# Router bias as a three-part bf16 matmul over 80 rows, with the output store moved from the sync queue to the scalar queue

A Trainium2 kernel in raw Bass, reviewed for correctness before it was run.

## The reference

~~~python
import numpy as np
import jax
import jax.numpy as jnp
def _softmax(x, axis=-1):
    return jax.nn.softmax(x, axis=axis)
def _gelu(x):
    return jax.nn.gelu(x, approximate=True)
def _silu(x):
    return jax.nn.silu(x)
def _sigmoid(x):
    return jax.nn.sigmoid(x)
def _layernorm(x, axis=-1, eps=1e-05):
    m = jnp.mean(x, axis=axis, keepdims=True)
    v = jnp.var(x, axis=axis, keepdims=True)
    return (x - m) / jnp.sqrt(v + eps)
def _scatter_add(tgt, idx, src, axis=0):
    return tgt.at[idx].add(src)
def _segment_sum(src, seg, n):
    return jax.ops.segment_sum(src, seg, n)
kernel_name = 'mk_seq_preln_d1_jaxref_r8_752ed8'
def setup_inputs(seed: int=0):
    np.random.seed(seed)
    _w = jnp.asarray
    def _L0_attn_setup():
        import jax, jax.numpy as jnp
        import numpy as np
        B, L, D, F = (4, 512, 128, 64)
        def _reference_tuple_inner(x, W_spec, W_decay, b_decay, freqs, W_out):
            Bb, Ll, _ = x.shape
            nf = freqs.shape[0]
            decay = jax.nn.sigmoid(jnp.einsum('bld,df->blf', x, W_decay) + b_decay)
            omega = freqs * 0.1
            rot = jnp.cos(omega) + 1j * jnp.sin(omega)
            spectral = jnp.einsum('bld,df->blf', x, W_spec)
            u = (spectral[..., :nf] + 1j * spectral[..., nf:]).astype(jnp.complex64)
            a = decay.astype(jnp.complex64) * rot
            def step(h, au):
                a_t, u_t = au
                h = a_t * h + u_t
                return (h, h)
            h0 = jnp.zeros((Bb, nf), dtype=jnp.complex64)
            a_t = jnp.transpose(a, (1, 0, 2))
            u_t = jnp.transpose(u, (1, 0, 2))
            h_final, hs = jax.lax.scan(step, h0, (a_t, u_t))
            hs = jnp.transpose(hs, (1, 0, 2))
            y = jnp.concatenate([hs.real, hs.imag], axis=-1)
            out = jnp.einsum('blf,fd->bld', y, W_out)
            return (out, (h_final.real, h_final.imag))
        key = jax.random.key(seed)
        ks = jax.random.split(key, 6)
        scale = 1.0 / np.sqrt(D)
        return {'x': jax.random.normal(ks[0], (B, L, D), dtype=jnp.float32), 'W_spec': jax.random.normal(ks[1], (D, 2 * F), dtype=jnp.float32) * scale, 'W_decay': jax.random.normal(ks[2], (D, F), dtype=jnp.float32) * scale, 'b_decay': jax.random.normal(ks[3], (F,), dtype=jnp.float32) * 0.02, 'freqs': jax.random.normal(ks[4], (F,), dtype=jnp.float32), 'W_out': jax.random.normal(ks[5], (2 * F, D), dtype=jnp.float32) * (1.0 / np.sqrt(2 * F))}
    _L0_attn_in = _L0_attn_setup()
    def _L0_ffn_setup():
        import jax, jax.numpy as jnp
        import numpy as np
        H = 8
        KD = 128
        TOPK = 8
        NUM_KEYS = 32
        N_EXPERTS = NUM_KEYS * NUM_KEYS
        N_DIM = 128
        BN_EPS = 1e-05
        def gelu_new(x):
            c = jnp.sqrt(jnp.asarray(2.0 / jnp.pi, x.dtype))
            return 0.5 * x * (1.0 + jnp.tanh(c * (x + 0.044715 * x * x * x)))
        key = jax.random.key(seed)
        ks = jax.random.split(key, 5)
        b, s = (2, 128)
        x = jax.random.normal(ks[0], (b, s, N_DIM), dtype=jnp.float32)
        w_q = jax.random.normal(ks[1], (N_DIM, 2 * H * KD), dtype=jnp.float32) * 0.02
        bn_gamma = jnp.ones((2 * H * KD,), dtype=jnp.float32)
        bn_beta = jnp.zeros((2 * H * KD,), dtype=jnp.float32)
        keys = jax.random.normal(ks[2], (H, NUM_KEYS, 2, KD), dtype=jnp.float32) * 0.02
        down_embed = jax.random.normal(ks[3], (N_EXPERTS, N_DIM), dtype=jnp.float32) * 0.02
        up_embed = jax.random.normal(ks[4], (N_EXPERTS, N_DIM), dtype=jnp.float32) * 0.02
        return {'x': x, 'w_q': w_q, 'bn_gamma': bn_gamma, 'bn_beta': bn_beta, 'keys': keys, 'down_embed': down_embed, 'up_embed': up_embed}
    _L0_ffn_in = _L0_ffn_setup()
    _d = {'L0_attn_x': _L0_attn_in['x'], 'L0_attn_W_spec': _L0_attn_in['W_spec'], 'L0_attn_W_decay': _L0_attn_in['W_decay'], 'L0_attn_b_decay': _L0_attn_in['b_decay'], 'L0_attn_freqs': _L0_attn_in['freqs'], 'L0_attn_W_out': _L0_attn_in['W_out'], 'L0_ffn_w_q': _L0_ffn_in['w_q'], 'L0_ffn_bn_gamma': _L0_ffn_in['bn_gamma'], 'L0_ffn_bn_beta': _L0_ffn_in['bn_beta'], 'L0_ffn_keys': _L0_ffn_in['keys'], 'L0_ffn_down_embed': _L0_ffn_in['down_embed'], 'L0_ffn_up_embed': _L0_ffn_in['up_embed']}
    _x0 = _d['L0_attn_x']
    _d['L0_attn_x'] = jax.random.normal(jax.random.fold_in(jax.random.key(seed), 1), (8, 512, 128), dtype=_x0.dtype)
    del _x0
    return _d
def reference(L0_attn_x, L0_attn_W_spec, L0_attn_W_decay, L0_attn_b_decay, L0_attn_freqs, L0_attn_W_out, L0_ffn_w_q, L0_ffn_bn_gamma, L0_ffn_bn_beta, L0_ffn_keys, L0_ffn_down_embed, L0_ffn_up_embed):
    def _L0_attn_ref(x, W_spec, W_decay, b_decay, freqs, W_out):
        import jax, jax.numpy as jnp
        import numpy as np
        B, L, D, F = (4, 512, 128, 64)
        def _reference_tuple_inner(x, W_spec, W_decay, b_decay, freqs, W_out):
            Bb, Ll, _ = x.shape
            nf = freqs.shape[0]
            decay = jax.nn.sigmoid(jnp.einsum('bld,df->blf', x, W_decay) + b_decay)
            omega = freqs * 0.1
            rot = jnp.cos(omega) + 1j * jnp.sin(omega)
            spectral = jnp.einsum('bld,df->blf', x, W_spec)
            u = (spectral[..., :nf] + 1j * spectral[..., nf:]).astype(jnp.complex64)
            a = decay.astype(jnp.complex64) * rot
            def step(h, au):
                a_t, u_t = au
                h = a_t * h + u_t
                return (h, h)
            h0 = jnp.zeros((Bb, nf), dtype=jnp.complex64)
            a_t = jnp.transpose(a, (1, 0, 2))
            u_t = jnp.transpose(u, (1, 0, 2))
            h_final, hs = jax.lax.scan(step, h0, (a_t, u_t))
            hs = jnp.transpose(hs, (1, 0, 2))
            y = jnp.concatenate([hs.real, hs.imag], axis=-1)
            out = jnp.einsum('blf,fd->bld', y, W_out)
            return (out, (h_final.real, h_final.imag))
        return _reference_tuple_inner(x, W_spec, W_decay, b_decay, freqs, W_out)[0]
    def _L0_ffn_ref(x, w_q, bn_gamma, bn_beta, keys, down_embed, up_embed):
        import jax, jax.numpy as jnp
        import numpy as np
        H = 8
        KD = 128
        TOPK = 8
        NUM_KEYS = 32
        N_EXPERTS = NUM_KEYS * NUM_KEYS
        N_DIM = 128
        BN_EPS = 1e-05
        def gelu_new(x):
            c = jnp.sqrt(jnp.asarray(2.0 / jnp.pi, x.dtype))
            return 0.5 * x * (1.0 + jnp.tanh(c * (x + 0.044715 * x * x * x)))
        b, n, d = x.shape
        q = jnp.einsum('bnd,de->bne', x, w_q)
        mean = jnp.mean(q, axis=(0, 1))
        var = jnp.var(q, axis=(0, 1))
        q = (q - mean) * jax.lax.rsqrt(var + BN_EPS) * bn_gamma + bn_beta
        q = q.reshape(b, n, 2, H, KD).transpose(2, 0, 1, 3, 4)
        sim = jnp.einsum('pbnhd,hkpd->pbnhk', q, keys)
        sx, ix = jax.lax.top_k(sim[0], TOPK)
        sy, iy = jax.lax.top_k(sim[1], TOPK)
        all_scores = (sx[..., :, None] + sy[..., None, :]).reshape(b, n, H, TOPK * TOPK)
        all_indices = (ix[..., :, None] * NUM_KEYS + iy[..., None, :]).reshape(b, n, H, TOPK * TOPK)
        scores, pk = jax.lax.top_k(all_scores, TOPK)
        indices = jnp.take_along_axis(all_indices, pk, axis=-1)
        wd = down_embed[indices]
        wu = up_embed[indices]
        h = jnp.einsum('bnd,bnhkd->bnhk', x, wd)
        h = gelu_new(h)
        h = jax.nn.softmax(scores, axis=-1) * h
        out = jnp.einsum('bnhk,bnhkd->bnd', h, wu)
        return out
    x = L0_attn_x
    x = x + _L0_attn_ref(_layernorm(x, axis=-1), L0_attn_W_spec, L0_attn_W_decay, L0_attn_b_decay, L0_attn_freqs, L0_attn_W_out)
    x = x + _L0_ffn_ref(_layernorm(x, axis=-1), L0_ffn_w_q, L0_ffn_bn_gamma, L0_ffn_bn_beta, L0_ffn_keys, L0_ffn_down_embed, L0_ffn_up_embed)
    return x
_drawn_inputs = setup_inputs
def setup_inputs(seed=0):
    import zlib
    import numpy as np
    out = dict(_drawn_inputs(seed))
    spreads = {'L0_ffn_bn_gamma': (1.0, 0.6), 'L0_ffn_bn_beta': (0.0, 0.8)}
    factors = {'L0_attn_b_decay': 8.0,
     'L0_ffn_w_q': 8.0,
     'L0_ffn_keys': 8.0,
     'L0_ffn_down_embed': 8.0,
     'L0_ffn_up_embed': 8.0}
    for name, (base, spread) in spreads.items():
        noise = np.random.default_rng([zlib.crc32(name.encode()), seed]).standard_normal(out[name].shape)
        drawn = base * np.exp(spread * noise) if base else spread * noise
        out[name] = jnp.asarray(drawn.astype(out[name].dtype))
    for name, factor in factors.items():
        out[name] = (out[name] * factor).astype(out[name].dtype)
    return out
~~~

## The kernel before

This version passed the check below.

Parts that the change does not touch are left out, as marked.

~~~python
from contextlib import ExitStack
import math
import concourse.bass as bass
from concourse import mybir
ALU = mybir.AluOpType
ACT = mybir.ActivationFunctionType
AX = mybir.AxisListType
F32 = mybir.dt.float32
F16 = mybir.dt.float16
U32 = mybir.dt.uint32
P = 128
D = 128
SEQ = 512
GROUPS = 8
TILES = SEQ // P
NTOK = GROUPS * SEQ
F = 64
H = 8
KD = 128
NK = 32
TOP = 8
HF = 2 * H
LO = 8
CH = TILES * H
COLS = SEQ // 2
EPS = 1e-5
ROUND = 1.5 * 2.0 ** 23
COARSE = 1.5 * 2.0 ** 10
WSCALE = 2.0 ** 14
PAIRS = [(a, b) for a in range(TOP) for b in range(TOP) if (a + 1) * (b + 1) <= TOP]
NP = len(PAIRS)
AROWS = ((0, 1, 8), (1, 2, 4), (2, 4, 2), (4, 8, 1))
def wait(eng, sem, value):
    if isinstance(value, int) and value <= 0:
        return
    eng.wait_ge(sem, value)
class Chain:
    def __init__(self, eng, sem):
# ... lines 39 to 50 left out
def touch(dve, sem, value, cell):
    wait(dve, sem, value)
    dve.memset(cell, 0.0)
def steps(eng, nstages, body):
    first = nstages - 1 + (nstages - 1) % 2
    last = GROUPS - GROUPS % 2
    for s in range(first):
        body(s, s % 2)
    with eng.Fori(first // 2, last // 2) as i:
        for q in range(2):
            body(i * 2 + q, q)
    for s in range(last, GROUPS + nstages - 1):
        body(s, s % 2)
def active(s, lag):
    return not isinstance(s, int) or 0 <= s - lag < GROUPS
def build(nc, x, w_spec, w_decay, b_decay, freqs, w_out, w_q, bn_gamma, bn_beta, keys, down, up, out):
    with ExitStack() as whole:
        def sb(name, shape, dt=F32, ctx=whole):
            return ctx.enter_context(nc.sbuf_tensor(name, shape, dt))
        def sem(name):
            return whole.enter_context(nc.semaphore(name))
        banks = [whole.enter_context(nc.psum_tensor(f"bank{i}", [P, 512], F32)) for i in range(8)]
        x_sb = sb("x_sb", [P, NTOK])
        xn2T_all = sb("xn2T_all", [P, NTOK])
        ident = sb("ident", [P, P])
        ones = sb("ones", [P, P])
        eps_row = sb("eps_row", [P, TILES])
        downT = sb("downT", [P, LO, P])
        up_sb = sb("up_sb", [P, LO, D])
        fold_M = sb("fold_M", [P, HF * NK])
        fold_b = sb("fold_b", [HF, HF * NK])
        own_block = sb("own_block", [HF, HF * NK])
        ident_w = sb("ident_w", [P, P])
        xs = sb("xs", [P, 2, SEQ])
        idle = sb("idle", [1, 2 * (TILES + 3)])
        half_pow = sb("half_pow", [P, 16])
        xs_in = [sem("xs_in0"), sem("xs_in1")]
        xr = x.rearrange("b (c p) d -> p (b c) d", p=P)
        with ExitStack() as ctx:
            def a(name, shape, dt=F32):
                return sb(name, shape, dt, ctx)
            wq_sb = a("wq_sb", [P, HF * KD])
            keys_sb = a("keys_sb", [P, 2, 2, KD])
            down_sb = a("down_sb", [P, LO, D])
            gb_sb = a("gb_sb", [2 * HF, KD])
            wspec = a("wspec", [P, 2 * F])
            wswap = a("wswap", [P, 2 * F])
# ... lines 98 to 119 left out
            gsin = a("gsin", [P, 2, SEQ])
            st2 = a("st2", [P, 2, TILES, 6])
            mv2 = a("mv2", [P, 2, TILES, 2])
            ve1 = a("ve1", [P, 2, TILES])
            ve2 = a("ve2", [P, 2, TILES])
            rs2 = a("rs2", [P, 2, TILES])
            xn2 = a("xn2", [P, 2, TILES, D + 1])
            zeros = a("zeros", [P, D + 1])
            wqT = a("wqT", [P, HF, P])
            keysT = a("keysT", [P, HF, NK])
            gbT = a("gbT", [P, 2 * HF])
            gram = a("gram", [P, P + 1])
            prod = a("prod", [P, HF, P])
            stat = a("stat", [P, 7, HF])
            normA = a("normA", [P, HF])
            normB = a("normB", [P, HF])
            keysA = a("keysA", [P, HF, NK])
            x_first, x_rest, f_in, w_in, w_late = sem("x_first"), sem("x_rest"), sem("f_in"), sem("w_in"), sem("w_late")
            consts, tables, table_step, sines = sem("consts"), sem("tables"), sem("table_step"), sem("sines")
            aggr1, rstd1, xn1_done = sem("aggr1"), sem("rstd1"), sem("xn1_done")
            xn1_psum, xn1T_done, spec_mm, decay_mm = sem("xn1_psum"), sem("xn1T_done"), sem("spec_mm"), sem("decay_mm")
            decay_done, rotated, pin_done, scanned = sem("decay_done"), sem("rotated"), sem("pin_done"), sem("scanned")
            rot_out, rot_out2, out_mm, x1_done = sem("rot_out"), sem("rot_out2"), sem("out_mm"), sem("x1_done")
            aggr2, rstd2, xn2_done = sem("aggr2"), sem("rstd2"), sem("xn2_done")
            xn2_psum, xn2T_done, gram_done = sem("xn2_psum"), sem("xn2T_done"), sem("gram_done")
            pool_chain, dve_chain = sem("pool_chain"), sem("dve_chain")
            late_mm, late_ev = sem("late_mm"), sem("late_ev")
            tp1, spec_u, spec_s, dec_p, out_p, tp2, gram_p = banks[:7]
            late_p = banks[7], tp1
            with nc.Block() as block:
                @block.sync
                def _(sp):
                    sp.dma_start(x_sb[:, 0:2 * SEQ].rearrange("p (t d) -> p t d", d=D), xr[:, 0:2 * TILES, :]).then_inc(x_first, 16)
                    for dst, src in ((wspec[:, :], w_spec), (wswap[:, 0:F], w_spec[:, F:2 * F]),
                                     (wswap[:, F:2 * F], w_spec[:, 0:F]), (wout[:, :], w_out),
                                     (woutsw[0:F, :], w_out[F:2 * F, :]), (woutsw[F:P, :], w_out[0:F, :])):
                        sp.dma_start(dst, src).then_inc(w_in, 16)
                    sp.dma_start(x_sb[:, 2 * SEQ:].rearrange("p (t d) -> p t d", d=D), xr[:, 2 * TILES:, :]).then_inc(x_rest, 16)
                    for dst, src in ((gb_sb[0:HF, :], bn_gamma.rearrange("(j k) -> j k", k=KD)),
                                     (gb_sb[HF:2 * HF, :], bn_beta.rearrange("(j k) -> j k", k=KD)),
# ... lines 160 to 162 left out
                                     (wq_sb[:, :], w_q)):
                        sp.dma_start(dst, src).then_inc(w_late, 16)
                TABLE_STEPS = 13
                LATE, LATE_FIRST = 9, 5
                W_FREQ, W_IN, W_LATE = 16 * 2, 16 * 10, 16 * 6
                @block.gpsimd
                def _(pool):
                    pool.memset(half_pow[:, :], -0.5)
                    pool.memset(eps_row[:, :], EPS)
                    pool.iota(pos_t[:, :], pattern=[[1, SEQ]], base=0, channel_multiplier=0,
                              allow_small_or_imprecise_dtypes=True).then_inc(tables, 1)
                    pool.memset(zeros[:, :], 0.0)
                    pool.memset(ones[:, :], 1.0)
                    pool.memset(xn2[:, :, :, D:D + 1], 1.0).then_inc(consts, 1)
                    pool.wait_ge(consts, 1)
                    pool.affine_select(out=ident[:, :], in_=zeros[:, 0:P], compare_op=ALU.not_equal, fill=1.0,
                                       base=0, pattern=[[-1, P]], channel_multiplier=1).then_inc(consts, 1)
                    pool.affine_select(out=ident_w[:, :], in_=zeros[:, 0:P], compare_op=ALU.not_equal, fill=WSCALE,
                                       base=0, pattern=[[-1, P]], channel_multiplier=1)
                    ob_ = own_block[:, :].rearrange("p (j k) -> p j k", k=NK)
                    pool.affine_select(out=ob_, in_=ones[0:HF, 0:1].unsqueeze(2).to_broadcast([HF, HF, NK]), compare_op=ALU.is_equal,
                                       fill=0.0, base=0, pattern=[[-1, HF], [0, NK]], channel_multiplier=1)
                    def body(s, q):
                        g, g1, g2, r = s, s - 1, s - 2, 1 - q
                        if active(s, 0):
                            wait(pool, aggr1, g + 1)
                            chain.wait(chain.done(pool.tensor_tensor(ve1[:, q, :], mv1[:, q, :, 1], eps_row[:, :], ALU.add)))
                            pool.tensor_tensor(rs1[:, q, :], ve1[:, q, :], half_pow[:, 0:TILES], ALU.pow).then_inc(rstd1, 1)
                        if active(s, 2):
                            wait(pool, aggr2, g2 + 1)
                            chain.wait(chain.done(pool.tensor_tensor(ve2[:, q, :], mv2[:, q, :, 1], eps_row[:, :], ALU.add)))
                            pool.tensor_tensor(rs2[:, q, :], ve2[:, q, :], half_pow[:, 0:TILES], ALU.pow).then_inc(rstd2, 1)
                        if active(s, 1):
                            wait(pool, rotated, g1 + 1)
                            wait(pool, scanned, g1 - 1)
                            pool.tensor_tensor(pin[:, r, :], rot1[:, r, :], rot2[:, r, :], ALU.add).then_inc(pin_done, 1)
                        if active(s, 1):
                            if isinstance(s, int) and s == 1:
                                pool.wait_ge(sines, 2)
                            wait(pool, scanned, g1 + 1)
                            wait(pool, out_mm, g1 - 1)
                            pool.tensor_tensor(gcos[:, r, :], state[:, r, :], cosT[:, :], ALU.mult).then_inc(rot_out, 1)
                        chain.restart()
                    chain = Chain(pool, pool_chain)
                    steps(pool, 3, body)
                @block.scalar
                def _(act):
# ... lines 210 to 215 left out
                    def late_copies(n0, n1):
                        for n in range(n0, n1):
# ... lines 218 to 221 left out
                            elif n < 6:
                                dst = keysT[:, (n - 4) * H:(n - 3) * H, :]
                                src = bank[:, 0:H * NK].rearrange("p (h k) -> p h k", k=NK)
                            elif n < 8:
                                dst, src = downT[:, 4 * (n - 6):4 * (n - 5), :], bank[:, :].rearrange("p (j d) -> p j d", d=P)
                            else:
                                dst, src = gbT[:, :], bank[:, 0:2 * HF]
                            act.copy(dst, src).then_inc(late_ev, 1)
                    def body(s, q):
                        g, g1, g2, r = s, s - 1, s - 2, 1 - q
                        if isinstance(s, int) and s == 1:
# ... lines 233 to 236 left out
                        if active(s, 1):
                            wait(act, decay_mm, g1 + 1)
                            wait(act, scanned, g1 - 1)
                            act.activation(decay[:, r, :], dec_p[:, :], ACT.Sigmoid, bias=bdec[:, 0:1]).then_inc(decay_done, 1)
                        if active(s, 0):
                            wait(act, xn1_psum, g + 1)
# ... lines 243 to 247 left out
                        if active(s, 2):
                            wait(act, xn2_psum, g2 + 1)
                            act.copy(xn2T_all[:, bass.ds(g2 * SEQ, SEQ)], tp2[:, :]).then_inc(xn2T_done, 1)
                    steps(act, 3, body)
                @block.vector
                def _(dve):
                    done = [0]
                    def then(ins):
                        ins.then_inc(table_step, 1)
                        done[0] += 1
# ... lines 258 to 260 left out
                    def rotation_tables():
# ... lines 262 to 277 left out
                        assert done[0] == TABLE_STEPS
                    def body(s, q):
                        g, g1, g2, r = s, s - 1, s - 2, 1 - q
                        def tile(group, c):
# ... lines 282 to 293 left out
                        if active(s, 2):
                            wait(dve, out_mm, g2 + 1)
                            dve.tensor_tensor(x_sb[:, bass.ds(g2 * SEQ, SEQ)], out_p[:, :],
                                              x_sb[:, bass.ds(g2 * SEQ, SEQ)], ALU.add).then_inc(x1_done, 1)
                            touch(dve, x1_done, g2 + 1, idle[:, 2 * TILES + q:2 * TILES + q + 1])
                            for c in range(TILES):
# ... lines 300 to 306 left out
                        if active(s, 1):
                            wait(dve, spec_mm, g1 + 1)
                            wait(dve, pin_done, g1 - 1)
                            dve.tensor_tensor(rot1[:, r, :], spec_u[:, :], cosT[:, :], ALU.mult)
                            dve.tensor_tensor(rot2[:, r, :], spec_s[:, :], sinT[:, :], ALU.mult).then_inc(rotated, 1)
                        if active(s, 2):
                            wait(dve, rstd2, g2 + 1)
# ... lines 314 to 326 left out
                        if active(s, 1):
# ... lines 328 to 331 left out
                            dve.tensor_tensor_scan(out=state[:, r, :], data0=decay[:, r, :], data1=pin[:, r, :],
                                                   initial=0.0, op0=ALU.mult, op1=ALU.add).then_inc(scanned, 1)
                            wait(dve, scanned, g1 + 1)
                            dve.tensor_tensor(gsin[:, r, :], state[:, r, :], sinT[:, :], ALU.mult).then_inc(rot_out2, 1)
                        chain.restart()
                    chain = Chain(dve, dve_chain)
                    steps(dve, 3, body)
                @block.tensor
                def _(pe):
                    pe.wait_ge(consts, 2)
                    pe.matmul(gram_p[:, 0:P + 1], zeros[:, 0:P], zeros[:, :], start=True, stop=False)
                    def late_transposes(n0, n1):
                        for n in range(n0, n1):
# ... lines 345 to 358 left out
                            m.then_inc(late_mm, 1)
                    def body(s, q):
                        g, g1, g2, r = s, s - 1, s - 2, 1 - q
                        if isinstance(s, int) and s == GROUPS + 1:
                            late_transposes(LATE_FIRST, LATE)
                        if active(s, 2):
# ... lines 365 to 367 left out
                            for c in range(TILES):
                                pe.matmul(out_p[:, c * D:(c + 1) * D], gcos[:, q, c * P:(c + 1) * P], wout[:, :], start=True, stop=False)
                                m = pe.matmul(out_p[:, c * D:(c + 1) * D], gsin[:, q, c * P:(c + 1) * P], woutsw[:, :], start=False, stop=True)
                            m.then_inc(out_mm, 1)
                        if active(s, 1):
                            if isinstance(s, int) and s == 1:
                                pe.wait_ge(w_in, W_IN)
                            wait(pe, xn1T_done, g1 + 1)
                            wait(pe, rotated, g1)
                            pe.matmul(spec_u[:, :], wspec[:, :], xn1T[:, r, :], start=True, stop=True)
                            pe.matmul(spec_s[:, :], wswap[:, :], xn1T[:, r, :], start=True, stop=True).then_inc(spec_mm, 1)
                            wait(pe, decay_done, g1)
                            pe.matmul(dec_p[:, :], wdec[:, :], xn1T[:, r, :], start=True, stop=True).then_inc(decay_mm, 1)
                        if active(s, 0):
                            wait(pe, xn1_done, g + 1)
# ... lines 383 to 385 left out
                            m.then_inc(xn1_psum, 1)
                        if isinstance(s, int) and s == GROUPS:
                            pe.wait_ge(w_late, W_LATE)
                            late_transposes(0, LATE_FIRST)
                        if active(s, 2):
                            wait(pe, xn2_done, g2 + 1)
                            for c in range(TILES):
                                pe.matmul(gram_p[:, 0:P + 1], xn2[:, q, c, 0:D], xn2[:, q, c, :], start=False, stop=False)
                            wait(pe, xn2T_done, g2)
                            for c in range(TILES):
                                m = pe.transpose(tp2[:, c * P:(c + 1) * P], xn2[:, q, c, 0:D], ident[:, :])
                            m.then_inc(xn2_psum, 1)
                    steps(pe, 3, body)
                    pe.matmul(gram_p[:, 0:P + 1], zeros[:, 0:P], zeros[:, :], start=False, stop=True).then_inc(gram_done, 1)
            fold_t, fold_rs, fold_m, fold_b1, fold_ev = (sem("fold_t"), sem("fold_rs"), sem("fold_m"), sem("fold_b1"),
                                                         sem("fold_ev"))
            fold = sem("fold")
            PER = 3
            SETS = [(b, range(b * PER, min((b + 1) * PER, HF))) for b in range((HF + PER - 1) // PER)]
            with nc.Block() as block:
                @block.sync
                def _(sp):
                    sp.wait_ge(xn2T_done, GROUPS)
                    for q in range(2):
                        sp.dma_start(xs[:, q, :], xn2T_all[:, q * SEQ:(q + 1) * SEQ]).then_inc(xs_in[q], 16)
                @block.vector
                def _(dve):
                    done = [0]
                    def then(ins):
                        ins.then_inc(fold, 1)
                        done[0] += 1
                        dve.wait_ge(fold, done[0])
                    dve.wait_ge(gram_done, 1)
                    then(dve.tensor_scalar(gram[:, :], gram_p[:, 0:P + 1], 1.0 / NTOK, None, ALU.mult))
                    for b, js in SETS:
                        dve.wait_ge(fold_t, b + 1)
                        t = banks[b][:, 0:len(js) * (P + 1)].rearrange("p (j d) -> p j d", d=P + 1)
                        dve.tensor_tensor(prod[:, js[0]:js[-1] + 1, :], t[:, :, 0:P], wqT[:, js[0]:js[-1] + 1, :], ALU.mult)
                        ins = dve.tensor_copy(stat[:, 0, js[0]:js[-1] + 1], t[:, :, P])
                    then(ins)
                    then(dve.tensor_reduce(stat[:, 1, :], prod[:, :, :], AX.X, ALU.add))
                    then(dve.tensor_tensor(stat[:, 2, :], stat[:, 0, :], stat[:, 0, :], ALU.mult))
                    then(dve.tensor_tensor(stat[:, 3, :], stat[:, 1, :], stat[:, 2, :], ALU.subtract))
                    then(dve.tensor_scalar(stat[:, 4, :], stat[:, 3, :], 0.0, EPS, ALU.max, ALU.add))
                    dve.wait_ge(fold_rs, 1)
                    then(dve.tensor_tensor(normA[:, :], stat[:, 5, :], gbT[:, 0:HF], ALU.mult))
                    dve.tensor_tensor(keysA[:, :, :], keysT[:, :, :], normA[:, :].unsqueeze(2).to_broadcast([P, HF, NK]),
                                      ALU.mult).then_inc(fold, 1)
                    done[0] += 1
                    then(dve.tensor_tensor(stat[:, 6, :], stat[:, 0, :], normA[:, :], ALU.mult))
                    then(dve.tensor_tensor(normB[:, :], gbT[:, HF:2 * HF], stat[:, 6, :], ALU.subtract))
                    assert done[0] == 10
                    dve.wait_ge(fold_b1, 1)
                    dve.tensor_tensor(fold_b[:, :], banks[6][0:HF, :], own_block[:, :], ALU.mult).then_inc(fold_ev, 1)
                @block.gpsimd
                def _(pool):
                    pool.wait_ge(fold, 6)
                    pool.tensor_tensor(stat[:, 5, :], stat[:, 4, :], half_pow[:, :], ALU.pow).then_inc(fold_rs, 1)
                @block.tensor
                def _(pe):
                    pe.wait_ge(fold, 1)
                    for b, js in SETS:
                        for k, j in enumerate(js):
                            m = pe.matmul(banks[b][:, k * (P + 1):(k + 1) * (P + 1)], wq_sb[:, j * KD:(j + 1) * KD], gram[:, :],
                                          start=True, stop=True)
                        m.then_inc(fold_t, 1)
                    pe.wait_ge(fold, 8)
                    for j in range(HF):
                        m = pe.matmul(banks[5][:, j * NK:(j + 1) * NK], wqT[:, j, :], keysA[:, j, :], start=True, stop=True)
                    m.then_inc(fold_m, 1)
                    pe.wait_ge(fold, 10)
                    pe.matmul(banks[6][0:HF, :], normB[:, :], keysT[:, :, :].rearrange("p j k -> p (j k)"), start=True, stop=True).then_inc(fold_b1, 1)
                @block.scalar
                def _(act):
                    act.wait_ge(fold_m, 1)
                    act.copy(fold_M[:, :], banks[5][:, :]).then_inc(fold_ev, 1)
        with ExitStack() as ctx:
            def a(name, shape, dt=F32):
                return sb(name, shape, dt, ctx)
            RC, CC = 8, 2
            RS, CS = P // RC, 2 * LO // CC
            MID = (LO - 1) / 2.0
            sim = a("sim", [P, TILES, HF, NK])
            best = a("best", [P, 2, CH, TOP])
            bidx = a("bidx", [P, 2, CH, TOP], U32)
            idx = a("idx", [P, 2, 2, CH, TOP])
            cand = a("cand", [P, CH, NP])
# ... lines 473 to 491 left out
            X = a("X", [P, P, COLS], F16)
# ... lines 493 to 495 left out
            wsb = a("wsb", [P, LO, SEQ])
            ob = a("ob", [P, 2, SEQ])
            simp, gp, wp, slot_p, up_p = banks[0:2], banks[2:4], banks[4:6], banks[6], banks[7]
            out_sent = [sem("out_sent0"), sem("out_sent1")]
            sim_mm = [sem(f"sim_mm{c}") for c in range(TILES)]
            sim_ev = [sem(f"sim_ev{c}") for c in range(TILES)]
            g_mm, g_ev, w_mm, w_ev, wg_done, up_mm = sem("g_mm"), sem("g_ev"), sem("w_mm"), sem("w_ev"), sem("wg_done"), sem("up_mm")
            axis_top, gap_done, exp_done, w_done = sem("axis_top"), sem("gap_done"), sem("exp_done"), sem("w_done")
            e_done, slots_mm, slots_ev, idx_done = sem("e_done"), sem("slots_mm"), sem("slots_ev"), sem("idx_done")
            act_chain = sem("act_chain")
            built, fin = sem("built"), sem("fin")
            NB = 8
            TB = COLS // NB
            half_ready = sem("half_ready")
            with nc.Block() as block:
                @block.sync
                def _(sp):
                    def body(s, q):
                        if not isinstance(s, int) or 2 <= s < GROUPS:
                            wait(sp, sim_mm[TILES - 1], s - 1)
                            sp.dma_start(xs[:, q, :], xn2T_all[:, bass.ds(s * SEQ, SEQ)]).then_inc(xs_in[q], 16)
                        if active(s, 2):
                            wait(sp, fin, s - 2 + 1)
                            sp.dma_start(out[bass.ds(s - 2, 1)].rearrange("b (c p) d -> p (b c) d", p=P),
                                         ob[:, q, :].rearrange("p (c d) -> p c d", d=D)).then_inc(out_sent[q], 16)
                    steps(sp, 3, body)
                    for q in range(2):
                        sp.wait_ge(out_sent[q], 16 * GROUPS // 2)
                @block.tensor
                def _(pe):
                    pe.wait_ge(fold_ev, 2)
                    def body(s, q):
                        g, g1, g2 = s, s - 1, s - 2
                        if active(s, 0):
                            pe.wait_ge(xs_in[q], xs_count(s, q))
                            for c in range(TILES):
                                wait(pe, sim_ev[(c + 2) % TILES], g + 1 if c >= 2 else g)
                                pe.matmul(simp[c % 2][:, :], xs[:, q, c * P:(c + 1) * P], fold_M[:, :], start=True, stop=False)
                                pe.matmul(simp[c % 2][:, :], ones[0:HF, :], fold_b[:, :], start=False, stop=True).then_inc(sim_mm[c], 1)
                        if active(s, 2):
                            for l in range(LO):
                                wait(pe, g_ev, g2 * LO + max(l - 1, 0))
                                pe.matmul(gp[l % 2][:, :], downT[:, l, :], xn2T_all[:, bass.ds(g2 * SEQ, SEQ)],
                                          start=True, stop=True).then_inc(g_mm, 1)
                            wait(pe, built, g2 + 1)
                            for b in range(NB):
                                wait(pe, w_ev, g2 * NB + max(b - 1, 0))
                                for t in range(b * TB, (b + 1) * TB):
                                    o = wp[b % 2][:, (t % TB) * 2 * LO:(t % TB + 1) * 2 * LO]
                                    pe.matmul(o, X[:, :, t], Yhi[:, :, t], start=True, stop=False)
                                    m = pe.matmul(o, X[:, :, t], Ylo[:, :, t], start=False, stop=True)
                                m.then_inc(w_mm, 1)
                        if active(s, 1):
                            wait(pe, e_done, g1 + 1)
# ... lines 550 to 556 left out
                        if active(s, 2):
                            wait(pe, fin, g2)
                            for c in range(TILES):
                                wait(pe, wg_done, g2 * TILES + c + 1)
                                pe.matmul(up_p[:, c * D:(c + 1) * D], ident_w[:, :], x_sb[:, bass.ds(g2 * SEQ + c * P, P)],
                                          start=True, stop=False)
                                for l in range(LO):
                                    m = pe.matmul(up_p[:, c * D:(c + 1) * D], wsb[:, l, c * P:(c + 1) * P], up_sb[:, l, :],
                                                  start=False, stop=(l == LO - 1))
                            m.then_inc(up_mm, 1)
                    def xs_count(s, q):
                        return (s - q) * 8 + 16
                    steps(pe, 3, body)
                @block.scalar
                def _(act):
                    chain = Chain(act, act_chain)
                    def body(s, q):
                        g, g1, g2 = s, s - 1, s - 2
                        if active(s, 0):
                            for c in range(TILES):
                                wait(act, sim_mm[c], g + 1)
                                wait(act, axis_top, g)
                                act.copy(sim[:, c, :, :], simp[c % 2][:, :].rearrange("p (j k) -> p j k", k=NK)).then_inc(sim_ev[c], 1)
                        if active(s, 2):
                            wait(act, wg_done, g2 * TILES)
# ... lines 582 to 591 left out
                        if active(s, 1):
                            E_, W_ = slot_p[:, 0:COLS], slot_p[:, COLS:2 * COLS]
                            wait(act, slots_mm, g1 + 1)
                            wait(act, built, g1)
                            rounded = chain.done(act.activation(sl[:, 0, :], E_, ACT.Identity, bias=round_up[:, 0:1], scale=1.0 / LO))
                            act.activation(sl[:, 1, :], E_, ACT.Identity, bias=half_off[:, 0:1])
                            act.copy(whi[:, :], W_)
                            act.copy(sl[:, 2, :], W_)
                            chain.wait(rounded)
                            for j in range(RC):
                                ins = act.activation(rowid[:, j, :], sl[:, 0, :], ACT.Identity, bias=unrow[:, j:j + 1])
                            ins.then_inc(slots_ev, 1)
                        if active(s, 0):
                            wait(act, axis_top, g + 1)
                            wait(act, e_done, g - 1)
                            act.activation(idx[:, q, 0, :, :], bidx[:, 0, :, :], ACT.Copy, scale=float(NK))
                            act.activation(idx[:, q, 1, :, :], bidx[:, 1, :, :], ACT.Identity, bias=low_off[:, 0:1]).then_inc(idx_done, 1)
                            wait(act, gap_done, g + 1)
                            wait(act, w_done, g)
                            act.activation(ex[:, :, :], gap[:, q, :, :], ACT.Exp).then_inc(exp_done, 1)
                        if active(s, 2):
                            wait(act, up_mm, g2 + 1)
                            wait(act, out_sent[q], out_count(s, q))
                            act.activation(ob[:, q, :], up_p[:, :], ACT.Copy, scale=1.0 / WSCALE).then_inc(fin, 1)
                        chain.restart()
                    def out_count(s, q):
                        return (s - q) * 8 - 16
                    act.wait_ge(half_ready, 1)
                    steps(act, 3, body)
                @block.gpsimd
                def _(pool):
                    def body(s, q):
                        g1, g2, r = s - 1, s - 2, 1 - q
                        if active(s, 1):
                            wait(pool, gap_done, g1 + 1)
                            wait(pool, idx_done, g1 + 1)
                            wait(pool, slots_mm, g1)
                            k = 0
                            for a0, a1, nb in AROWS:
                                n = (a1 - a0) * nb
                                o = ecand[:, :, k:k + n].rearrange("p c (a b) -> p c a b", b=nb)
                                ia = idx[:, r, 0, :, a0:a1].unsqueeze(3).to_broadcast([P, CH, a1 - a0, nb])
                                ib = idx[:, r, 1, :, 0:nb].unsqueeze(2).to_broadcast([P, CH, a1 - a0, nb])
                                ins = pool.tensor_tensor(o, ia, ib, ALU.add)
                                k += n
                            pairs = chain.done(ins)
                            chain.wait(pairs)
                            for c, (pa, pb) in enumerate(PAIRS):
                                k0 = (pa + 1) * (pb + 1) - 1
                                n = TOP - k0
                                e = eq[:, :, k0:]
                                chain.wait(chain.done(pool.tensor_scalar(e, posu[:, r, :, k0:], float(c), None, ALU.is_equal)))
                                src = ecand[:, :, c:c + 1].to_broadcast([P, CH, n])
                                dst = eslot[:, :, :] if c == 0 else e
                                chain.wait(chain.done(pool.tensor_tensor(dst, e, src, ALU.mult)))
                                if c:
                                    ins = pool.tensor_tensor(eslot[:, :, k0:], eslot[:, :, k0:], e, ALU.add)
# ... lines 649 to 653 left out
                        if active(s, 2):
                            wait(pool, g_ev, (g2 + 1) * LO)
                            for c in range(TILES):
                                wait(pool, w_ev, g2 * NB + NB // 2 * (c // 2 + 1))
                                w = wsb[:, :, c * P:(c + 1) * P]
                                pool.tensor_tensor(w, w, act_g[:, :, c * P:(c + 1) * P], ALU.mult).then_inc(wg_done, 1)
                    chain = Chain(pool, pool_chain)
                    steps(pool, 3, body)
                @block.vector
                def _(dve):
# ... lines 664 to 669 left out
                    chain = Chain(dve, dve_chain)
                    def body(s, q):
                        g, g1, g2, r = s, s - 1, s - 2, 1 - q
                        if active(s, 2):
# ... lines 674 to 689 left out
                            dve.tensor_tensor(Ylo[:, :, :], Ylo[:, :, :], wlo[:, :].unsqueeze(1).to_broadcast([P, 2 * LO, COLS]),
                                              ALU.mult).then_inc(built, 1)
                        if active(s, 1):
                            wait(dve, exp_done, g1 + 1)
# ... lines 694 to 696 left out
                            dve.scalar_tensor_tensor(out=wslot[:, :, :], in0=ex[:, :, :], scalar=WSCALE,
                                                     in1=einv[:, :].unsqueeze(2).to_broadcast([P, CH, TOP]),
                                                     op0=ALU.mult, op1=ALU.mult).then_inc(w_done, 1)
                        if active(s, 0):
                            n = 2 * (TILES + 1)
# ... lines 702 to 727 left out
                            dve.tensor_tensor(gap[:, q, :, :], top[:, :, :], top[:, :, 0:1].to_broadcast([P, CH, TOP]),
                                              ALU.subtract).then_inc(gap_done, 1)
                        chain.restart()
                    steps(dve, 3, body)
_INS = ['L0_attn_x', 'L0_attn_W_spec', 'L0_attn_W_decay', 'L0_attn_b_decay', 'L0_attn_freqs', 'L0_attn_W_out',
        'L0_ffn_w_q', 'L0_ffn_bn_gamma', 'L0_ffn_bn_beta', 'L0_ffn_keys', 'L0_ffn_down_embed', 'L0_ffn_up_embed']
_OUTS = [((GROUPS, SEQ, D), 'float32')]
def kernel(**inputs):
# ... lines 736 to 741 left out
    for name in _INS:
        v = _np.ascontiguousarray(inputs[name])
        arrays[f"in_{name}_dram"] = v
        args.append(nc.dram_tensor(f"in_{name}_dram", v.shape, _mybir.dt.from_np(v.dtype), kind="ExternalInput").ap())
    for i, (shape, dtype) in enumerate(_OUTS):
        dt = _mybir.dt.from_np(_np.dtype(dtype))
        args.append(nc.dram_tensor(f"out_{i}_dram", shape, dt, kind="ExternalOutput").ap())
# ... lines 749 to 753 left out
~~~

## The change

The folded router bias was added to each score tile by a small fp32 matmul. Now it is split into three bf16 parts stacked at rows 0, 32 and 64 of `fold_b`, and one bf16 matmul against `ones_b` adds all three, keeping fp32 accuracy at the cheaper bf16 rate. The block mask and the zeroed `normB` columns are prepared on GpSimd in the fold block. The output store is issued by the scalar engine right after it writes `ob`, which leaves the sync engine with only the `xs` prefetch.

~~~diff
--- before.py
+++ after.py
@@ -6,8 +6,9 @@
 ACT = mybir.ActivationFunctionType
 AX = mybir.AxisListType
 F32 = mybir.dt.float32
 F16 = mybir.dt.float16
+BF16 = mybir.dt.bfloat16
 U32 = mybir.dt.uint32
 P = 128
 D = 128
 SEQ = 512
@@ -19,8 +20,9 @@
 KD = 128
 NK = 32
 TOP = 8
 HF = 2 * H
+BROWS = 64 + HF
 LO = 8
 CH = TILES * H
 COLS = SEQ // 2
 EPS = 1e-5
@@ -77,10 +79,11 @@
         eps_row = sb("eps_row", [P, TILES])
         downT = sb("downT", [P, LO, P])
         up_sb = sb("up_sb", [P, LO, D])
         fold_M = sb("fold_M", [P, HF * NK])
-        fold_b = sb("fold_b", [HF, HF * NK])
-        own_block = sb("own_block", [HF, HF * NK])
+        fold_b = sb("fold_b", [BROWS, HF * NK], BF16)
+        own_block = sb("own_block", [BROWS, HF * NK])
+        ones_b = sb("ones_b", [BROWS, P], BF16)
         ident_w = sb("ident_w", [P, P])
         xs = sb("xs", [P, 2, SEQ])
         idle = sb("idle", [1, 2 * (TILES + 3)])
         half_pow = sb("half_pow", [P, 16])
@@ -131,9 +134,10 @@
             gram = a("gram", [P, P + 1])
             prod = a("prod", [P, HF, P])
             stat = a("stat", [P, 7, HF])
             normA = a("normA", [P, HF])
-            normB = a("normB", [P, HF])
+            normB = a("normB", [P, BROWS])
+            bias = a("bias", [BROWS, 2, HF * NK])
             keysA = a("keysA", [P, HF, NK])
             x_first, x_rest, f_in, w_in, w_late = sem("x_first"), sem("x_rest"), sem("f_in"), sem("w_in"), sem("w_late")
             consts, tables, table_step, sines = sem("consts"), sem("tables"), sem("table_step"), sem("sines")
             aggr1, rstd1, xn1_done = sem("aggr1"), sem("rstd1"), sem("xn1_done")
@@ -178,11 +182,8 @@
                     pool.affine_select(out=ident[:, :], in_=zeros[:, 0:P], compare_op=ALU.not_equal, fill=1.0,
                                        base=0, pattern=[[-1, P]], channel_multiplier=1).then_inc(consts, 1)
                     pool.affine_select(out=ident_w[:, :], in_=zeros[:, 0:P], compare_op=ALU.not_equal, fill=WSCALE,
                                        base=0, pattern=[[-1, P]], channel_multiplier=1)
-                    ob_ = own_block[:, :].rearrange("p (j k) -> p j k", k=NK)
-                    pool.affine_select(out=ob_, in_=ones[0:HF, 0:1].unsqueeze(2).to_broadcast([HF, HF, NK]), compare_op=ALU.is_equal,
-                                       fill=0.0, base=0, pattern=[[-1, HF], [0, NK]], channel_multiplier=1)
                     def body(s, q):
                         g, g1, g2, r = s, s - 1, s - 2, 1 - q
                         if active(s, 0):
                             wait(pool, aggr1, g + 1)
@@ -399,8 +400,9 @@
                     pe.matmul(gram_p[:, 0:P + 1], zeros[:, 0:P], zeros[:, :], start=False, stop=True).then_inc(gram_done, 1)
             fold_t, fold_rs, fold_m, fold_b1, fold_ev = (sem("fold_t"), sem("fold_rs"), sem("fold_m"), sem("fold_b1"),
                                                          sem("fold_ev"))
             fold = sem("fold")
+            blocks = sem("blocks")
             PER = 3
             SETS = [(b, range(b * PER, min((b + 1) * PER, HF))) for b in range((HF + PER - 1) // PER)]
             with nc.Block() as block:
                 @block.sync
@@ -432,14 +434,28 @@
                     dve.tensor_tensor(keysA[:, :, :], keysT[:, :, :], normA[:, :].unsqueeze(2).to_broadcast([P, HF, NK]),
                                       ALU.mult).then_inc(fold, 1)
                     done[0] += 1
                     then(dve.tensor_tensor(stat[:, 6, :], stat[:, 0, :], normA[:, :], ALU.mult))
-                    then(dve.tensor_tensor(normB[:, :], gbT[:, HF:2 * HF], stat[:, 6, :], ALU.subtract))
+                    normB3 = normB[:, :].rearrange("p (n j) -> p n j", j=HF)[:, 0:BROWS // HF:2, :]
+                    then(dve.tensor_tensor(normB3, gbT[:, HF:2 * HF].unsqueeze(1).to_broadcast([P, 3, HF]),
+                                           stat[:, 6, :].unsqueeze(1).to_broadcast([P, 3, HF]), ALU.subtract))
                     assert done[0] == 10
                     dve.wait_ge(fold_b1, 1)
-                    dve.tensor_tensor(fold_b[:, :], banks[6][0:HF, :], own_block[:, :], ALU.mult).then_inc(fold_ev, 1)
+                    then(dve.tensor_tensor(bias[:, 0, :], banks[6][0:BROWS, :], own_block[:, :], ALU.mult))
+                    then(dve.tensor_copy(fold_b[:, :], bias[:, 0, :]))
+                    then(dve.tensor_tensor(bias[:, 1, :], bias[:, 0, :], fold_b[:, :], ALU.subtract))
+                    then(dve.tensor_copy(fold_b[0:64, :], bias[0:64, 1, :]))
+                    dve.tensor_tensor(fold_b[0:32, :], bias[0:32, 1, :], fold_b[0:32, :], ALU.subtract).then_inc(fold_ev, 1)
                 @block.gpsimd
                 def _(pool):
+                    pool.memset(ones_b[:, :], 1.0)
+                    pool.memset(normB[:, :], 0.0)
+                    pool.memset(own_block[:, :], 0.0).then_inc(blocks, 1)
+                    own = own_block[:, :].rearrange("p (j k) -> p j k", k=NK)
+                    for n in range(3):
+                        pool.wait_ge(blocks, n + 1)
+                        pool.affine_select(out=own, in_=own, compare_op=ALU.not_equal, fill=1.0, base=-32 * n,
+                                           pattern=[[-1, HF], [0, NK]], channel_multiplier=1).then_inc(blocks, 1)
                     pool.wait_ge(fold, 6)
                     pool.tensor_tensor(stat[:, 5, :], stat[:, 4, :], half_pow[:, :], ALU.pow).then_inc(fold_rs, 1)
                 @block.tensor
                 def _(pe):
@@ -453,9 +469,9 @@
                     for j in range(HF):
                         m = pe.matmul(banks[5][:, j * NK:(j + 1) * NK], wqT[:, j, :], keysA[:, j, :], start=True, stop=True)
                     m.then_inc(fold_m, 1)
                     pe.wait_ge(fold, 10)
-                    pe.matmul(banks[6][0:HF, :], normB[:, :], keysT[:, :, :].rearrange("p j k -> p (j k)"), start=True, stop=True).then_inc(fold_b1, 1)
+                    pe.matmul(banks[6][0:BROWS, :], normB[:, :], keysT[:, :, :].rearrange("p j k -> p (j k)"), start=True, stop=True).then_inc(fold_b1, 1)
                 @block.scalar
                 def _(act):
                     act.wait_ge(fold_m, 1)
                     act.copy(fold_M[:, :], banks[5][:, :]).then_inc(fold_ev, 1)
@@ -510,16 +526,13 @@
             with nc.Block() as block:
                 @block.sync
                 def _(sp):
                     def body(s, q):
-                        if not isinstance(s, int) or 2 <= s < GROUPS:
-                            wait(sp, sim_mm[TILES - 1], s - 1)
-                            sp.dma_start(xs[:, q, :], xn2T_all[:, bass.ds(s * SEQ, SEQ)]).then_inc(xs_in[q], 16)
-                        if active(s, 2):
-                            wait(sp, fin, s - 2 + 1)
-                            sp.dma_start(out[bass.ds(s - 2, 1)].rearrange("b (c p) d -> p (b c) d", p=P),
-                                         ob[:, q, :].rearrange("p (c d) -> p c d", d=D)).then_inc(out_sent[q], 16)
-                    steps(sp, 3, body)
+                        wait(sp, sim_mm[TILES - 1], s - 1)
+                        sp.dma_start(xs[:, q, :], xn2T_all[:, bass.ds(s * SEQ, SEQ)]).then_inc(xs_in[q], 16)
+                    with sp.Fori(1, GROUPS // 2) as i:
+                        for q in range(2):
+                            body(i * 2 + q, q)
                     for q in range(2):
                         sp.wait_ge(out_sent[q], 16 * GROUPS // 2)
                 @block.tensor
                 def _(pe):
@@ -530,9 +543,9 @@
                             pe.wait_ge(xs_in[q], xs_count(s, q))
                             for c in range(TILES):
                                 wait(pe, sim_ev[(c + 2) % TILES], g + 1 if c >= 2 else g)
                                 pe.matmul(simp[c % 2][:, :], xs[:, q, c * P:(c + 1) * P], fold_M[:, :], start=True, stop=False)
-                                pe.matmul(simp[c % 2][:, :], ones[0:HF, :], fold_b[:, :], start=False, stop=True).then_inc(sim_mm[c], 1)
+                                pe.matmul(simp[c % 2][:, :], ones_b[:, :], fold_b[:, :], start=False, stop=True).then_inc(sim_mm[c], 1)
                         if active(s, 2):
                             for l in range(LO):
                                 wait(pe, g_ev, g2 * LO + max(l - 1, 0))
                                 pe.matmul(gp[l % 2][:, :], downT[:, l, :], xn2T_all[:, bass.ds(g2 * SEQ, SEQ)],
@@ -612,8 +625,11 @@
                         if active(s, 2):
                             wait(act, up_mm, g2 + 1)
                             wait(act, out_sent[q], out_count(s, q))
                             act.activation(ob[:, q, :], up_p[:, :], ACT.Copy, scale=1.0 / WSCALE).then_inc(fin, 1)
+                            wait(act, fin, g2 + 1)
+                            act.dma_start(out[bass.ds(g2, 1)].rearrange("b (c p) d -> p (b c) d", p=P),
+                                          ob[:, q, :].rearrange("p (c d) -> p c d", d=D)).then_inc(out_sent[q], 16)
                         chain.restart()
                     def out_count(s, q):
                         return (s - q) * 8 - 16
                     act.wait_ge(half_ready, 1)
~~~

## The check

The check is the build for the chip, then a run in the instruction-level simulator with its race detector on. The run must end, and the outputs must be finite and agree with the reference within bounds. The ways it can end:

A. it passes
B. a data race: two accesses to the same memory (SBUF, PSUM or DRAM) that nothing orders, a PSUM bank conflict among them
C. a semaphore race: a wait that different increments can meet, or an increment or clear that is not ordered with a wait and can change what the wait sees
D. deadlock or hang: instructions wait on each other for ever, whether the build finds the cycle, the simulator stops, or the run times out
E. NaN or inf turns up in an output or on the way
F. wrong values: finite, but they differ from the reference by more than the check allows
G. a read of memory that was never written or still holds another tile's data, or an access out of bounds
H. the build refuses the kernel: no space, an operand or instruction that the hardware rules do not allow, or a check of the builder such as low-precision accumulation
I. the chip stops the program with an error

## The review, before the run

**Mask and row layout.** `own_block` is zeroed, then three in-place selects fill 1.0 where `p - j - 32*n == 0`. That marks rows 0–15, 32–47 and 64–79, each at its own key block. Each select waits on `blocks` at `n + 1`, and the increments come from the memset and the preceding selects. `normB3` is `(n j)` with n = 5, sliced `0:5:2`, so it covers columns 0–15, 32–47 and 64–79 and its shape [P, 3, 16] matches both broadcasts. The remaining `normB` columns are zero from the memset, so PSUM rows 16–31 and 48–63 are written with finite zeros.

**Pool against DVE and PE.** The memsets of `ones_b` and `normB` and the last select (`blocks` reaches 4) have no direct waiter. All precede the pool `pow` that increments `fold_rs`. DVE takes `dve.wait_ge(fold_rs, 1)` before it writes `normB3` or reads `own_block`. PE follows through `fold` ≥ 10 and later `fold_ev` ≥ 2. The passing version already relied on in-order pool completion: the `zeros` memset is covered by a later `consts` increment.

**DVE split.** `fold` still reaches 10 at `normB3`, so the assert holds. PE's wait for 10 precedes `fold_b1`, which gates increments 11–14. Each step but the last goes through `then`, which waits for its own increment:
- hi is written to all 80 rows;
- the residual goes to `bias[:, 1, :]`;
- mid is written to rows 0–63;
- lo is written to rows 0–31.

Rows 64–79 end as hi, 32–47 as mid and 0–15 as lo. The last write, in place on an identical access pattern, carries the `fold_ev` increment. ACT supplies the other one, so PE's wait for 2 covers both.

**Numerics.** Three bf16 significands of 8 bits hold a 24-bit fp32 significand, so the split is exact for normal-range values. Multiplying by 1.0 is exact, and so is the sum of the three parts in fp32. The gap rows contribute 1.0 × 0. Top-k ordering should be as before.

**Matmul rules.** Both bias operands are bf16, start at partition 0 and use K = 80. The output is a full fp32 bank, accumulated with `start=False` after the fp32 matmul. The M = 80 fp32 product fills one 512-column bank. The kernel already mixes fp16 matmuls and casts, so narrow operands are not new. DVE operands all start at partition 0, and only one input of the mask multiply is in PSUM.

**PSUM.** Bank 6 is written by PE, then read by DVE after `fold_b1`. ACT reads bank 5 meanwhile. The next PE work waits for `fold_ev`.

**Space.** The whole-kernel buffers shrink by 768 B per partition (−1024 `fold_b`, +256 `ones_b`). `bias` adds 4 KiB and `normB` 256 B, in the first phase only. The largest buffer, the 64 KiB `X`, belongs to the later phase.

**Freed memory.** The last DVE instruction reads `bias`, whose space is reused in the next phase. ACT and pool writes there follow later DVE or PE signals, and DVE's own writes follow in program order; those that reach the bytes of `bias`, into `X`, come behind the wait on ACT's `slots_ev`.

**Output store on ACT.** `wait(act, fin, g2 + 1)` follows the activation that increments `fin`, so the DMA reads finished data. Reuse of `ob[:, q]` waits `(s - q) * 8 - 16`: 0 at s = 2 and 3, 16 at 4 and 5, 32 at 6 and 7, 48 at 8 and 9. These match the earlier stores per slot. Four stores per slot give 64, which equals SP's final `16 * GROUPS // 2`. No two stores on one `out_sent` overlap.

**SP prefetch.** `Fori(1, 4)` gives s = 2..7, exactly the old set of loads. Load s waits `sim_mm[3]` ≥ s − 1, so group s − 2 has left that `xs` slot. PE's count `(s - q) * 8 + 16` is 16, 32, 48, 64 per slot, and the fold block supplies the first 16. SP no longer waits on `fin`, which only removes a dependency. No cycle appears.

**Least trust.** The stepped slice in `normB3`, and the pool initialisation that reaches DVE only through `fold_rs`. Both close on reading.

Chances: A 87%, B 3%, C 2%, D 1%, E 1%, F 2%, G 1%, H 3%, I 0%.

Forecast: A

## The result

The version passed the check.

## Which parts matter

Each of these was run through the same check:

- the change without its part at lines 403 to 442 (from `PER = 3`) of the kernel before: was refused by the build ("AssertionError: tensor_tensor free size mismatch: AP[0] has 80 elements per partition, AP[1] has 16 elements per partition /   line 750, in kernel: build(nc, *args) /   line 412, in build: @block.vector")
- the change without its part at lines 457 to 521 (from `pe.matmul(banks[6][0:HF, :], normB[:, :], keysT[:, :, :].rearrange("p `) of the kernel before: was refused by the build ("AssertionError: matmul output partition dimension mismatch: expected 80 (lhsT free dimension), but got 16 /   line 768, in kernel: build(nc, *args) /   line 460, in build: @block.tensor")
- the change without its part at lines 534 to 616 (from `pe.matmul(simp[c % 2][:, :], ones[0:HF, :], fold_b[:, :], start=False,`) of the kernel before: was refused by the build ("AssertionError: matmul contraction dimension (K) mismatch: lhsT has 16, rhs has 80 /   line 537, in build: @block.tensor /   line 582, in _: steps(pe, 3, body)")

## Why

**The 80-row layout is complete.** `BROWS` is 64 + 16 = 80. `normB3`, the slice `[:, 0:BROWS // HF:2, :]` of `normB` in (n j) form, takes n = 0, 2, 4, so the bias columns sit at 0–15, 32–47 and 64–79. The three selects, with `base=-32 * n`, put ones where `p - j - 32 * n` is zero, at the same three row blocks. The rows between are finite because `pool.memset(normB[:, :], 0.0)` and `pool.memset(own_block[:, :], 0.0)` fill them. Without the first, the matmul into `banks[6]` would read unwritten columns of `normB` (not run).

**Pool setup precedes its readers.** No wait asks for `blocks` at 4, and none names the memsets of `ones_b` and `normB`. All precede the `pow` that increments `fold_rs`, and DVE passes `dve.wait_ge(fold_rs, 1)` before it writes `normB3` or reads `own_block`. PE reaches `ones_b` only after `fold_ev` at 2. Moving the `normB` memset below the `pow` would remove that order (not run).

**The split keeps the right part in each block.** The high part goes to all 80 rows. The middle part overwrites `fold_b[0:64, :]`, and the last subtraction overwrites `fold_b[0:32, :]`. High stays at 64–79, middle at 32–47, low at 0–15. Each step but the last goes through `then`, which waits for its own increment before the next step reads the result. Each residual subtracts the bf16 value actually stored, so three 8-bit significands recover an fp32 value whose low part stays in the normal range. Writing the middle part to `fold_b[:, :]` would lose the high part and give wrong scores (not run).

**Counts in the fold.** `normB3` is still the tenth `fold` increment, so `assert done[0] == 10` and PE's wait for 10 hold. The four new `then` calls come after `fold_b1`. `fold_ev` still gets one increment from DVE and one from ACT.

**The moved store.** On ACT, `wait(act, fin, g2 + 1)` stands between the activation that writes `ob` and the `dma_start` that reads it. Without it the DMA could read `ob` before the write lands (not run). The reuse wait `(s - q) * 8 - 16` is 0, 16, 32, 48 at s = 2, 4, 6, 8 for slot 0, and the same at s = 3, 5, 7, 9 for slot 1. Four stores per slot make the 64 in SP's final wait.

**The prefetch.** `sp.Fori(1, GROUPS // 2)` covers s = 2 to 7, the same loads as before, and each still waits for `sim_mm` at s - 1. PE's `xs_count` of 16, 32, 48, 64 per slot is met by one load from the fold block and three here.

**What the runs decide.** The full version passed. The three runs with a part left out were all refused over shapes: 80 against 16 in the DVE `tensor_tensor`, in the PSUM output and in the contraction. They show that these three parts of the widening have to be made together. The second part's line range also covers the SP edit, and the third's covers the ACT store, but both stopped at the shape error. No run tests the store move, the zero fills or the split's waits on their own, and none shows a speed gain.

## On a chip

In the printed waits, the Pool setup reaches DVE and PE only through the later `pow`. The Trainium skill's "GPSIMD Engine Reference" says consecutive Pool instructions are no barrier between cores, but that an instruction completes only when all eight cores are done, so the order should carry over. Whether a chip's fp32 matmul followed by a bf16 matmul into the same bank gives scores close enough to keep every top-k choice was not shown.

## The review in hindsight

The forecast was right. Two of its steps support it directly. One followed `fold_b` row by row through the overwrites ("Rows 64–79 end as hi, 32–47 as mid and 0–15 as lo"), and the other counted `out_sent` and `xs_in` per slot over all trips. It also closed the uninitialised gap rows by tying them to the `normB` memset, and it named `fold_rs` as the only path from the Pool setup to DVE.

One step could not be checked in full from the printed code. For the reuse of `bias` space in the next phase it says "DVE's own writes follow in program order". The first DVE lines of that phase are left out, and with them the wait on `slots_ev` before the writes into `X`.

## What to carry to other kernels

When an operand is widened to spread rows over several quadrants, change every producer, PSUM slice and contraction partner together; here each of the three partial versions run was refused with an 80-against-16 mismatch. When a store moves to the engine that produces its data, look for a wait on the producer's own completion before the `dma_start`: the Trainium skill's "DMA: Bandwidth & Descriptors" says DMA engines do not wait on semaphores, so the issuing sequencer must. Then recount the increments per slot against every reuse wait and the final wait.
